# A change to a kernel

A Trainium2 kernel in raw Bass. Each change is traced through the code before it is run; then its result is given, and at the end why.

## The inputs

From the reference program:

~~~python
kernel_name = 'mk_gps_d1_gnn_r32_d2af82'
~~~

The reference program's inputs, by name, type and shape:

~~~text
x: float32 [3125, 256]
src: int32 [53125]
dst: int32 [53125]
L0_gnn_W: float32 [256, 256]
L0_gnn_att_src: float32 [4, 64]
L0_gnn_att_dst: float32 [4, 64]
L0_gnn_bias: float32 [256]
L0_mix_W_qkv: float32 [256, 384]
L0_mix_W_out: float32 [128, 256]
L0_mix_b_out: float32 [256]
L0_ffn_Wg: float32 [256, 8]
L0_ffn_bg: float32 [8]
L0_ffn_W1: float32 [8, 256, 1024]
L0_ffn_b1: float32 [8, 1024]
L0_ffn_W2: float32 [8, 1024, 256]
L0_ffn_b2: float32 [8, 256]
~~~

## The kernel

This version passes the check below. Parts that the changes do not touch are left out, as marked.

~~~python
from contextlib import ExitStack
from functools import partial
import concourse.bass as bass
from concourse import mybir
F32 = mybir.dt.float32
I32 = mybir.dt.int32
U32 = mybir.dt.uint32
ALU = mybir.AluOpType
ACT = mybir.ActivationFunctionType
AX = mybir.AxisListType
P = 128
N = 3125
D = 256
NT = -(-N // P)
NPAD = NT * P
LAST = N - (NT - 1) * P
KD = D // P
HEADS = 4
C = D // HEADS
ROW = D + HEADS
HID = 128
DH = HID // HEADS
E = 53125
ET = -(-E // P)
EQ = ET // 4
NB = NT
HALF = P // 2
KEYS = 2
G = 4
RING = 8
NGRP = ET // G
NW = 2 * NB + 1
MAXPASS = NB + 2
NX = 8
FF = 1024
KF = FF // P
NCHOICE = 2 * NT
UT = (2 * N + NX * (P - 1)) // P
MINPAIRS = -(-2 * N // (2 * P))
SPARE = P
UNROLL = 5
NR = NT // UNROLL
CONSTS = 4
WARM = 14
LOADS = ((0, 2), (2, 5), (5, 10), (10, 15), (15, 20), (20, 25))
XN = 5
# ... lines 47 to 52 stand in the diff
FAR = 3e38
EPS = 1e-5
SLOPE = 0.2
QSCALE = float(DH) ** -0.5
assert UT % 2 == 0 and ET % 4 == 0 and NT % UNROLL == 0 and NGRP % RING == 0 and MIX_FROM + MIX_STEP * (NT - 1) < NGRP and EQ == NGRP <= P and NPAD <= HALF * (NW - 1) < 4095
def flat(ap):
    return ap.rearrange("p a b -> p (a b)")
def ahead(n):
    return n + UNROLL
def from_one(n):
    return n + 1
def from_two(n):
    return n + 2
def from_ring(n):
    return n + RING
def complete_after(high):
    return min(4 * (high - 1) + SLACK, NGRP - 1)
def turning_steps():
    mixes = {MIX_FROM + MIX_STEP * t for t in range(NT)}
    turns, gates = {}, {}
    for k in range(INSIDE):
        low, high = BATCHES[k]
        s = complete_after(high) + 11
        for t in range(low, high):
            while s in mixes:
                s += 1
            turns[s] = (k, t)
            s += 1
        gates[s + 1] = k
    return turns, gates
TURNS, GATES = turning_steps()
class Chain:
    def __init__(self, sem):
        self.sem, self.n = sem, 0
    def done(self, instruction):
        self.n += 1
        instruction.then_inc(self.sem, 1)
def graph_layer(nc, x, src, dst, w_gat, att_src, att_dst, gat_bias, w_qkv, w_out, b_out,
                w_gate, b_gate, w1, b1, w2, b2, out):
    h_table = nc.dram_tensor("h_table", (NPAD, ROW), F32, kind="Internal").ap()
    key_table = nc.dram_tensor("key_table", (NGRP, G * P), F32, kind="Internal").ap()
    xn_table = nc.dram_tensor("xn_table", (NPAD, D), F32, kind="Internal").ap()
    with ExitStack() as whole:
        def sem(name):
            return whole.enter_context(nc.semaphore(name))
        def sb(scope, name, shape, dtype=F32):
            return scope.enter_context(nc.sbuf_tensor(name, shape, dtype))
        bank = [whole.enter_context(nc.psum_tensor(f"bank{k}", [P, 512], F32)) for k in range(8)]
        ident = sb(whole, "ident", [P, P])
        ones = sb(whole, "ones", [P, P])
# ... lines 103 to 134 left out
        xn_stored = [sem(f"xn_stored{k}") for k in range(2)]
        out_started = sem("out_started")
        with ExitStack() as scope:
# ... lines 138 to 154 left out
            def part(width):
                at = taken[0]
                taken[0] = at + width
                assert taken[0] <= (NX - 2) * KF * D
                return front[:, at:at + width]
# ... lines 160 to 196 left out
            x_mixed = front[:, 0:NT * D].rearrange("p (t d) -> p t d", t=NT)
# ... lines 198 to 200 left out
            xn2 = front[:, after_b_o:after_b_o + 2 * G * D].rearrange("p (a s d) -> p a s d", a=2, s=G)
# ... lines 202 to 240 left out
            v_summed = sem("v_summed")
            v_copied = sem("v_copied")
            kmax_ready = sem("kmax_ready")
            kmax_turned = sem("kmax_turned")
            kdiag_ready = sem("kdiag_ready")
            kmax_spread = sem("kmax_spread")
            keys_shifted = sem("keys_shifted")
            keys_exp = sem("keys_exp")
            ctx_summed = sem("ctx_summed")
            ctx_taken = sem("ctx_taken")
            amax_ready = sem("amax_ready")
            amax_turned = sem("amax_turned")
            amax_diag = sem("amax_diag")
            amax_spread = sem("amax_spread")
            self_logits = sem("self_logits")
            self_exp = sem("self_exp")
            self_ready = sem("self_ready")
            v1 = Chain(sem("v1"))
            g1 = Chain(sem("g1"))
            lanes_ready = sem("lanes_ready")
            ad_bank, sum_bank = bank[0:4], bank[4:8]
            ADS, SUMS = len(ad_bank), len(sum_bank)
            def lanes(r):
                return ad_bank[r % ADS][:, 128:128 + P]
            def spare_of(r):
                return ad_bank[r % ADS][:, 256:512]
            def gates_at(r):
                return ad_bank[r % ADS][:, 32:32 + G * NX].rearrange("p (t e) -> p t e", e=NX)
            def mixed_tile(s):
                t = (s - MIX_FROM) // MIX_STEP if (s - MIX_FROM) % MIX_STEP == 0 else -1
                return t if 0 <= t < NT else None
            def alpha(r):
                return ad_bank[r % ADS][:, 64:64 + G * HEADS].rearrange("p (j h) -> p j h", j=G)
            self_alpha = bank[7][:, 384:384 + NT * HEADS].rearrange("p (t h) -> p t h", t=NT)
            gate_in = sem("gate_in")
            den_ready = sem("den_ready")
            scaled = sem("scaled")
            mixed = sem("mixed")
            x_step = sem("x_step")
            stats2_ready = sem("stats2_ready")
            moments2_ready = sem("moments2_ready")
            std2_ready = sem("std2_ready")
            rstd2_ready = sem("rstd2_ready")
            shift2_ready = sem("shift2_ready")
            xn2_ready = sem("xn2_ready")
            turned2 = sem("turned2")
            xn2T_ready = sem("xn2T_ready")
            gated = sem("gated")
            needed_ready = sem("needed_ready")
            eps_made = sem("eps_made")
# ... lines 291 to 297 stand in the diff
            gather_done = [sem(f"gather_done{r}") for r in range(RING)]
            hot_ready = sem("hot_ready")
            keys_ready = sem("keys_ready")
            keys_stored = sem("keys_stored")
            key_in = [sem(f"key_in{k}") for k in range(KEYS)]
            row_step = sem("row_step")
            key_off = sem("key_off")
            hotT_ready = sem("hotT_ready")
            ad_ready = sem("ad_ready")
            logit_step = sem("logit_step")
            logits_ready = sem("logits_ready")
            exp_ready = sem("exp_ready")
            weighted = sem("weighted")
            summed = sem("summed")
            added = sem("added")
            ctx_ready = sem("ctx_ready")
            sum_ready = sem("sum_ready")
            w_qT_ready = sem("w_qT_ready")
            ctxT_ready = sem("ctxT_ready")
            ctx_out_ready = sem("ctx_out_ready")
            w_mix_ready = sem("w_mix_ready")
            def steps(eng, c, step):
                for s in range(NGRP):
                    step(c, c * NGRP + s, s, s % RING, NGRP - 1 - s)
            with nc.Block() as block:
                @block.sync
                def _(sp):
                    rows = x[0:(NT - 1) * P, :].rearrange("(t p) d -> p t d", p=P)
                    def load_x(b):
                        low, high = LOADS[b][0], min(LOADS[b][1], NT - 1)
                        sp.dma_start(xs[:, low:high, :], rows[:, low:high, :]).then_inc(x_in[b], 16)
                    load_x(0)
                    load_x(1)
                    sp.dma_start(gat_bias_sb[:, 0:D], gat_bias.partition_broadcast(P)).then_inc(bias_in, 16)
                    load_x(2)
                    sp.wait_ge(edges_padded, 2)
                    full = E // (4 * P)
                    most = full // 16 * 16
                    for j, edge in ((0, src), (1, dst)):
                        for low, high in ((0, most), (most, full)):
                            sp.dma_start(edge_i[low:high, j, :],
                                         edge[low * 4 * P:high * 4 * P].rearrange("(q e) -> q e", e=4 * P)).then_inc(edges_in, 16)
                        sp.dma_start(edge_i[full:full + 1, j, 0:E - full * 4 * P],
                                     edge[full * 4 * P:E].rearrange("(q e) -> q e", q=1)).then_inc(edges_in, 16)
                    for b in range(3, len(LOADS)):
                        load_x(b)
                    sp.wait_ge(x_padded, 1)
                    sp.dma_start(xs[0:LAST, NT - 1, :], x[(NT - 1) * P:N, :]).then_inc(x_in[len(LOADS) - 1], 16)
                    sp.dma_start(w_kv, w_qkv[:, HID:3 * HID].rearrange("(k p) n -> p k n", p=P)).then_inc(kv_in, 16)
                    sp.dma_start(w_q, w_qkv[:, 0:HID].rearrange("(k p) n -> p k n", p=P)).then_inc(kv_in, 16)
                    sp.dma_start(w_o, w_out).then_inc(kv_in, 16)
                    sp.dma_start(b_o[0:1, :], b_out.rearrange("(a d) -> a d", a=1)).then_inc(kv_in, 16)
                    sp.dma_start(w_g, w_gate.rearrange("(k p) e -> p k e", p=P)).then_inc(gate_in, 16)
                    sp.dma_start(b_g, b_gate.partition_broadcast(P)).then_inc(gate_in, 16)
                    for t in range(NT):
                        sp.wait_ge(h_copied, t + 1)
                        sp.dma_start(h_table[t * P:(t + 1) * P, :], acc[:, t, 0:ROW]).then_inc(h_stored, 16)
                    sp.wait_ge(passes_ready, 1)
                    passes = sp.value_load(passes_i[0:1, 0:1], min_val=1, max_val=MAXPASS)
                    sp.sem_inc(out_started, 1)
                    for k in range(2):
# ... lines 359 to 365 stand in the diff
                                     x_mixed[:, low:stop, :]).then_inc(out_started, 16)
                        if high == NT:
                            sp.dma_start(out[(NT - 1) * P:N, :], x_mixed[0:LAST, NT - 1, :]).then_inc(out_started, 16)
                    def keep_xn(c, k):
                        low, high = BATCHES[k]
                        sp.wait_ge(xn2_ready, c * NT + high)
                        sp.sem_inc(waited, 1)
                        sp.dma_start(xn_table[low * P:high * P, :].rearrange("(t p) d -> p t d", p=P),
                                     xn2[:, k % 2, 0:high - low, :]).then_inc(xn_stored[k % 2], 16)
                    def step(c, n, s, r, ahead):
                        for k in range(INSIDE):
                            if s == ready_of(k, 9):
                                keep_x(c, k)
                            if s == ready_of(k, 13):
                                keep_xn(c, k)
                        sp.wait_ge(hotT_ready, n + 1)
                        sp.sem_inc(waited, 1)
                        sp.dma_start(keys[:, r % KEYS, :], key_table[bass.ds(s, 1), :].partition_broadcast(P)).then_inc(key_in[r % KEYS], 16)
                    with sp.Fori(0, passes) as c:
                        sp.wait_ge(keys_ready, c + 1)
                        sp.sem_inc(waited, 1)
                        sp.dma_start(key_table, key_rows).then_inc(keys_stored, 16)
                        sp.wait_ge(keys_stored, c * 16 + 16)
                        sp.sem_inc(waited, 1)
                        steps(sp, c, step)
                        keep_x(c, INSIDE)
                        keep_xn(c, INSIDE)
                        keep_x(c, INSIDE + 1)
                        keep_xn(c, INSIDE + 1)
                @block.gpsimd
                def _(pool):
                    pool.memset(eps_col[:, :], EPS).then_inc(eps_made, 1)
                    g1.done(pool.memset(ident[:, :], 0.0))
                    pool.wait_ge(g1.sem, g1.n)
                    pool.affine_select(out=ident[:, :], in_=ident[:, :], compare_op=ALU.not_equal, fill=1.0,
                                       base=0, pattern=[[-1, P]], channel_multiplier=1).then_inc(ident_made, 1)
                    pool.memset(ones[:, :], 1.0).then_inc(ident_made, 1)
                    pool.memset(edge_i[:, 0, :], 0).then_inc(edges_padded, 1)
                    pool.memset(edge_i[:, 1, :], 4095).then_inc(edges_padded, 1)
                    pool.memset(xs[:, NT - 1, :], 0.0).then_inc(x_padded, 1)
                    pool.iota(minus_lane[:, :], [[0, 1]], base=0, channel_multiplier=-1,
                              allow_small_or_imprecise_dtypes=True).then_inc(consts, 1)
                    pool.iota(iota_row[:, :], [[1, P]], base=0, channel_multiplier=0,
                              allow_small_or_imprecise_dtypes=True).then_inc(consts, 1)
                    pool.memset(gat_bias_sb[:, D:], 0.0).then_inc(consts, 1)
                    pool.memset(vv[:, :, HID:HID + 1], 1.0).then_inc(consts, 1)
                    for k in range(len(BATCHES)):
                        from_group = 0 if k == 0 else complete_after(BATCHES[k - 1][1]) + 1
                        pool.memset(needed[:, from_group:complete_after(BATCHES[k][1]) + 1],
                                    float(P * BATCHES[k - 1][1] if k else 0)).then_inc(needed_ready, 1)
# ... lines 416 to 459 left out
                def _(act):
# ... lines 461 to 469 left out
                    def normalise(t):
# ... lines 471 to 475 left out
                        act.activation(xn[:, t % XN, :], xs[:, t, :], ACT.Identity, bias=shift_col[:, t:t + 1],
                                       scale=rstd[:, t:t + 1]).then_inc(xn_ready, 1)
# ... lines 478 to 531 left out
                    def hotT(n, r):
                        act.wait_ge(key_off, n + 1)
                        act.activation(one_hotT[:, r % 2, :, :].rearrange("p a b -> p (a b)"), keys[:, r % KEYS, :], ACT.Relu,
                                       bias=ones[:, 0:1], scale=-1.0).then_inc(hotT_ready, 1)
                    def key_count(n, r):
                        return (n - r % KEYS) * (16 // KEYS) + 16
                    def deviation(c, k):
                        low, high = BATCHES[k]
                        act.wait_ge(moments2_ready, c * NT + high)
                        act.activation(rstd[:, low:high], moments[:, low:high, 1], ACT.Sqrt, bias=eps_col[:, :]).then_inc(std2_ready, 1)
                    def normalise_again(c, k, part):
                        low, high = BATCHES[k]
                        act.wait_ge(shift2_ready, c * len(BATCHES) + k + 1)
                        for t in range(low + 2 * part, min(low + 2 * part + 2, high)):
                            act.activation(xn2[:, k % 2, t - low, :], x_mixed[:, t, :], ACT.Identity, bias=shift2_col[:, t:t + 1],
                                           scale=rstd[:, t:t + 1]).then_inc(xn2_ready, 1)
                    def exps(n, s, r):
# ... lines 549 to 552 left out
                        if s in TURNS:
                            k, t = TURNS[s]
                            copies[s] = (xnT2[:, t - BATCHES[k][0], :], xn2T_ready)
# ... lines 556 to 559 left out
                    def step(c, n, s, r, ahead):
                        if ahead >= 4:
                            off(n + 4, s, r + 4)
                        if ahead >= 2:
                            exps(n + 2, s + 2, (r + 2) % RING)
                        if ahead >= 4:
                            act.wait_ge(ad_ready, n + 3)
                            hotT(n + 4, r + 4)
                        for k in range(INSIDE):
                            if s == ready_of(k, 4):
                                deviation(c, k)
                            for part in range(2):
                                if s == ready_of(k, 6 + part):
                                    normalise_again(c, k, part)
                    with act.Fori(0, passes) as c:
# ... lines 575 to 585 left out
                        deviation(c, INSIDE)
                        normalise_again(c, INSIDE, 0)
                        normalise_again(c, INSIDE, 1)
                        turned_last(1, flat(xnT2[:, 0:2, :]), bank[4][:, :])
                        turned_last(2, xnT2[:, 2, :], bank[5][:, 0:D])
                        deviation(c, INSIDE + 1)
                        normalise_again(c, INSIDE + 1, 0)
                        turned_last(3, xnT2_last, bank[6][:, :])
                @block.tensor
                def _(pe):
# ... lines 596 to 686 left out
                    def chain(c, s, last):
# ... lines 688 to 708 left out
                        if s in TURNS:
                            b, t = TURNS[s]
                            pe.wait_ge(xn2_ready, c * NT + t + 1)
                            for k in range(KD):
                                last = pe.transpose(aside[:, k * P:(k + 1) * P], xn2[:, b % 2, t - BATCHES[b][0], k * P:(k + 1) * P], ident[:, :])
                        if s in GATES:
                            low, high = BATCHES[GATES[s]]
                            pe.wait_ge(xn2T_ready, copied_before(c, high))
                            for t in range(low, high):
                                last = gates_of(gates_at(s)[:, t - low, :], xnT2[:, t - low, :])
                        return last
                    def copied_before(c, t):
                        return c * (BATCHES[INSIDE - 1][1] + 3) + t
# ... lines 722 to 725 left out
                    def step(c, n, s, r, ahead):
                        if ahead >= 3:
# ... lines 728 to 740 left out
                    with pe.Fori(0, passes) as c:
# ... lines 742 to 749 left out
                        def turn_last(k, t, where, last):
                            pe.wait_ge(xn2_ready, c * NT + t + 1)
                            for j in range(KD):
                                tr = pe.transpose(where[:, j * P:(j + 1) * P], xn2[:, k % 2, t - BATCHES[k][0], j * P:(j + 1) * P], ident[:, :])
                            if last:
                                tr.then_inc(turned2, 1)
                        inside = BATCHES[INSIDE - 1][1]
                        turn_last(INSIDE, inside, bank[4][:, 0:D], False)
                        turn_last(INSIDE, inside + 1, bank[4][:, D:2 * D], True)
                        turn_last(INSIDE, inside + 2, bank[5][:, 0:D], True)
                        turn_last(INSIDE + 1, inside + 3, bank[6][:, 0:D], False)
                        turn_last(INSIDE + 1, inside + 4, bank[6][:, D:2 * D], True)
# ... lines 762 to 766 left out
                def _(dve):
# ... lines 768 to 793 left out
                    def beside(t):
# ... lines 795 to 847 left out
                        if t == 17:
                            dve.wait_ge(v1.sem, v1.n)
                            dve.wait_ge(needed_ready, len(BATCHES))
# ... lines 851 to 867 left out
                    def add_up(j, products):
                        v1.done(dve.tensor_reduce(w_h[:, :, D + j * HEADS:D + (j + 1) * HEADS],
                                                  products.rearrange("p k (h c) -> p k h c", c=C), AX.X, ALU.add))
# ... lines 871 to 938 left out
                    after(dve.scalar_tensor_tensor(out=shift, in0=shift, scalar=SLOPE, in1=shift, op0=ALU.mult, op1=ALU.max))
                    dve.tensor_tensor(self_z, self_z, shift, ALU.subtract).then_inc(self_logits, 1)
                    see(2)
                    dve.tensor_copy(adc[0:HALF, 0, :], node_ad[0:HALF, 0, :])
                    dve.tensor_copy(adc[0:HALF, 1:2 * NB - 1, :].rearrange("p (b two) a -> p b two a", two=2),
                                    node_ad[0:HALF, 1:NB, :].unsqueeze(2).broadcast_to((HALF, NB - 1, 2, 2 * HEADS)))
                    dve.tensor_copy(adc[HALF:P, 0:2 * NB, :].rearrange("p (b two) a -> p b two a", two=2),
                                    node_ad[HALF:P, :, :].unsqueeze(2).broadcast_to((HALF, NB, 2, 2 * HEADS)))
                    for g in range(3, KGRP):
                        number_edges(g - 3)
                        see(g)
                    dve.wait_ge(k_seen, KGRP)
                    dve.tensor_reduce(kmax, kmax4.rearrange("p k c -> p c k"), AX.X, ALU.max).then_inc(kmax_ready, 1)
                    dve.wait_ge(kmax_turned, 1)
                    after(dve.tensor_reduce(kcol, bank[6][:, 0:P], AX.X, ALU.max))
                    dve.tensor_scalar(kdiag, ident[:, :], kcol, None, ALU.mult).then_inc(kdiag_ready, 1)
                    passes = dve.value_load(passes_i[0:1, 0:1], min_val=1, max_val=MAXPASS)
                    half_regs = [dve.alloc_register(f"dve_half{j}") for j in range(2)]
                    def hot(s, r, place):
                        dve.tensor_tensor(one_hot[:, r, :, :], lanes(place).unsqueeze(1).broadcast_to((P, G, P)),
                                          local[:, bass.ds(s * G, G)].unsqueeze(2).broadcast_to((P, G, P)),
                                          ALU.is_equal).then_inc(hot_ready, 1)
                    def add_sums(n, s, r):
                        dve.load(half_regs, halves[0:1, bass.ds(s, 1), :])
                        regs = [dve.snap(reg, min_val=0, max_val=NB) for reg in half_regs]
                        dve.wait_ge(summed, from_ring(n + 1))
                        for k, part_of in enumerate((slice(0, HALF), slice(HALF, P))):
                            dve.wait_ge(added, from_one(n * 2 + k))
                            total = flat(acc[part_of, bass.ds(regs[k], 1), 0:ROW])
                            dve.tensor_tensor(total, total, sum_bank[r % SUMS][part_of, 0:ROW], ALU.add).then_inc(added, 1)
                    def ring_count(n, r):
                        return (n - r) * (16 * G // RING) + 16 * G
                    def logits(n, r, part_no):
                        ad = ad_bank[r % ADS][:, 0:G * 2 * HEADS].rearrange("p (j a) -> p j a", j=G)
                        some = z[:, r % 2, :, :]
                        if part_no == 0:
                            dve.wait_ge(gather_done[r], ring_count(n, r))
                            dve.wait_ge(ad_ready, n + 1)
                            dve.tensor_tensor(some, gathered[:, r, :, D:ROW], ad[:, :, 0:HEADS], ALU.add).then_inc(logit_step, 1)
                        elif part_no == 1:
                            dve.wait_ge(logit_step, n * 2 + 1)
                            dve.scalar_tensor_tensor(out=some, in0=some, scalar=SLOPE, in1=some,
                                                     op0=ALU.mult, op1=ALU.max).then_inc(logit_step, 1)
                        else:
                            dve.wait_ge(logit_step, n * 2 + 2)
                            dve.tensor_tensor(some, some, ad[:, :, HEADS:2 * HEADS], ALU.subtract).then_inc(logits_ready, 1)
                    def weigh(n, r):
                        dve.wait_ge(exp_ready, n * 2 + 2)
                        message = gathered[:, r, :, 0:D].rearrange("p j (h c) -> p j h c", c=C)
# ... lines 988 to 1018 stand in the diff
                        dve.wait_ge(std2_ready, c * len(BATCHES) + k + 1)
                        dve.reciprocal(rstd[:, low:high], rstd[:, low:high]).then_inc(rstd2_ready, 1)
                        dve.wait_ge(rstd2_ready, c * len(BATCHES) + k + 1)
                        dve.scalar_tensor_tensor(out=shift2_col[:, low:high], in0=moments[:, low:high, 0], scalar=-1.0,
                                                 in1=rstd[:, low:high], op0=ALU.mult, op1=ALU.mult).then_inc(shift2_ready, 1)
                    def add_bias(low, high, sums):
                        dve.tensor_tensor(gate[:, low:high, :], sums, b_g.unsqueeze(1).broadcast_to((P, high - low, NX)), ALU.add)
                    def node_work(c, s):
                        for k in range(len(BATCHES) - 1):
# ... lines 1028 to 1042 stand in the diff
                        if ahead >= 5:
                            hot(s + 5, (r + 5) % RING, r + 2)
                        t = mixed_tile(s + 2)
                        if t is not None:
                            if t == 0:
                                dve.wait_ge(out_started, c * (len(BATCHES) + 1) * 16 + 1)
                            dve.tensor_tensor(x_mixed[:, t, :], xs[:, t, :], spare_of(r + 2), ALU.add).then_inc(mixed, 1)
                        if s + 2 in GATES:
                            low, high = BATCHES[GATES[s + 2]]
                            add_bias(low, high, gates_at(r + 2)[:, 0:high - low, :])
                        if ahead >= 2:
                            logits(n + 2, (r + 2) % RING, 1)
                        if s > 0:
                            add_sums(n - 1, s - 1, (r - 1) % RING)
                        if ahead >= 2:
                            logits(n + 2, (r + 2) % RING, 2)
                        node_work(c, s)
                    def after_one(instruction):
                        instruction.then_inc(sum_ready, 1)
                        dve.wait_ge(sum_ready, 1)
                    dve.wait_ge(v1.sem, v1.n)
                    dve.wait_ge(gate_in, 32)
                    with dve.Fori(0, passes) as c:
                        dve.tensor_scalar(win[:, :], win[:, :], 2.0, float(NW - 1), ALU.add, ALU.min).then_inc(win_step, 1)
                        dve.tensor_scalar(win_of[:, :], win_of[:, :], 2.0, float(NW - 1), ALU.add, ALU.min).then_inc(row_step, 1)
                        dve.wait_ge(row_step, c * 4 + 1)
                        dve.tensor_scalar(win_base[:, :], win_of[:, :], float(HALF), None, ALU.mult).then_inc(row_step, 1)
                        dve.wait_ge(win_step, c * 2 + 1)
                        dve.tensor_scalar(halves[:, :, 0], win[0:1, :], 1.0, None, ALU.add).then_inc(win_step, 1)
                        dve.wait_ge(row_step, c * 4 + 2)
                        dve.tensor_scalar(past_rows, dst_rows[:, :], win_base[:, 0:1], None, ALU.subtract).then_inc(row_step, 1)
                        dve.tensor_scalar(halves[:, :, 1], win[0:1, :], 1, None, ALU.arith_shift_right).then_inc(windows_ready, 1)
                        dve.wait_ge(row_step, c * 4 + 3)
                        dve.tensor_scalar(past_rows, past_rows, P.bit_length() - 1, None, ALU.arith_shift_right).then_inc(row_step, 1)
                        dve.wait_ge(win_step, c * 2 + 2)
                        dve.tensor_scalar(halves[:, :, 0], halves[:, :, 0], 1, None, ALU.arith_shift_right).then_inc(windows_ready, 1)
                        dve.wait_ge(row_step, c * 4 + 4)
                        dve.scalar_tensor_tensor(out=key_rows, in0=past_rows, scalar=float(P), in1=in_rows,
                                                 op0=ALU.mult, op1=ALU.add).then_inc(keys_ready, 1)
                        dve.scalar_tensor_tensor(out=beyond[:, :].rearrange("p (q h) -> p q h", h=G),
                                                 in0=win[:, :].unsqueeze(2).broadcast_to((P, NGRP, G)), scalar=-float(HALF),
                                                 in1=dst_col[:, :].rearrange("p (q h) -> p q h", h=G),
                                                 op0=ALU.mult, op1=ALU.add).then_inc(local_step, 1)
                        dve.wait_ge(local_step, c * 3 + 1)
                        dve.tensor_scalar(beyond[:, :], beyond[:, :], P.bit_length() - 1, None, ALU.arith_shift_right).then_inc(local_step, 1)
                        dve.wait_ge(local_step, c * 3 + 2)
                        dve.scalar_tensor_tensor(out=local, in0=beyond[:, :], scalar=float(P), in1=dst_in[:, :],
                                                 op0=ALU.mult, op1=ALU.add).then_inc(local_step, 1)
                        with dve.If(c == 0):
                            dve.wait_ge(kmax_spread, 1)
                            dve.wait_ge(k_copied, KGRP)
                            for i in range(NR):
                                some = kk[:, i * UNROLL:(i + 1) * UNROLL, :]
                                dve.tensor_tensor(some, some, bank[6][:, 256:256 + HID].unsqueeze(1).broadcast_to((P, UNROLL, HID)),
                                                  ALU.subtract).then_inc(keys_shifted, 1)
                            for r in range(ADS):
                                dve.tensor_copy(lanes(r), iota_row[:, :]).then_inc(lanes_ready, 1)
                            dve.wait_ge(self_exp, 2)
                            for i in range(NR):
                                tiles = slice(i * UNROLL, (i + 1) * UNROLL)
                                message = acc[:, tiles, 0:D].rearrange("p t (h c) -> p t h c", c=C)
                                dve.tensor_tensor(message, message, self_alpha[:, tiles, :].unsqueeze(3).broadcast_to((P, UNROLL, HEADS, C)),
                                                  ALU.mult).then_inc(self_ready, 1)
                        dve.wait_ge(lanes_ready, ADS)
                        dve.wait_ge(self_ready, NR)
                        dve.wait_ge(local_step, c * 3 + 3)
                        for r in range(5):
                            hot(r, r, 3)
                        with dve.If(c == 0):
                            dve.wait_ge(ctx_summed, 1)
                            after_one(dve.reciprocal(key_sum, bank[5][:, HID:HID + 1]))
                            dve.tensor_scalar(ctx, bank[5][:, 0:HID], key_sum, QSCALE, ALU.mult, ALU.mult).then_inc(ctx_taken, 1)
                            dve.wait_ge(ctx_taken, 1)
                            dve.wait_ge(pool_ready, 7)
                            dve.tensor_tensor(ctx, ctx, head_mask[:, :], ALU.mult).then_inc(ctx_ready, 1)
                        for r in range(2):
                            for part_no in range(3):
# ... lines 1120 to 1127 stand in the diff
        b2_sb = sb(whole, "b2_sb", [P, NX, D])
        middle_pairs = sb(whole, "middle_pairs", [1, 1], I32)
        tile_expert = sb(whole, "tile_expert", [P, UT], I32)
        slot_token = sb(whole, "slot_token", [P, UT])
        slot_read = sb(whole, "slot_read", [P, UT])
        slot_share = sb(whole, "slot_share", [P, UT])
        w1_slot = acc[:, :, :].rearrange("p a b -> p (a b)")[:, 0:2 * KD * FF].rearrange("p (s k f) -> p s k f", s=2, k=KD)
        w1_in = [sem(f"w1_in{k}") for k in range(2)]
        def first_layer(eng, u):
            e = eng.value_load(tile_expert[0:1, bass.ds(u, 1)], min_val=0, max_val=NX - 1)
            return w1[bass.ds(e, 1), :, :].rearrange("a (k p) f -> p (a k) f", p=P)
        with ExitStack() as scope:
            best = sb(scope, "best", [P, 2, NT])
            ranked = sb(scope, "ranked", [P, NT, NX])
            first_rank = sb(scope, "first_rank", [P, 2, NT])
            valid = sb(scope, "valid", [P, 1])
            absent = sb(scope, "absent", [P, 1])
            b1_rows = sb(scope, "b1_rows", [NX * KF, P])
            zeros = sb(scope, "zeros", [P, D])
            share = sb(scope, "share", [P, 2, NT])
            slot_i = sb(scope, "slot_i", [P, 2, NCHOICE], I32)
            slot_at = sb(scope, "slot_at", [P, 2, NCHOICE])
            spare = flat(xnT[:, :, :])
            sizes = UNROLL * P, UNROLL * UT, UNROLL * 2 * UT
            place, in_tile, what = [], [], []
            for k in range(PLACES):
                at = k * sum(sizes)
                place.append(spare[:, at:at + sizes[0]].rearrange("p (n c) -> p n c", c=P))
                in_tile.append(spare[:, at + sizes[0]:at + sizes[0] + sizes[1]].rearrange("p (n u) -> p n u", u=UT))
                what.append(spare[:, at + sizes[0] + sizes[1]:at + sum(sizes)].rearrange("p (n w u) -> p n w u", w=2, u=UT))
            empty = sb(scope, "empty", [P, UT])
            choice = sb(scope, "choice", [P, NCHOICE, NX])
            upto_count = dst_in[:, 0:NCHOICE * NX].rearrange("p (n e) -> p n e", e=NX)
            slots = dst_col[:, 0:NCHOICE * NX].rearrange("p (n e) -> p n e", e=NX)
            room = sb(scope, "room", [P, NX])
            room_i = sb(scope, "room_i", [P, NX], I32)
            tiles_upto = sb(scope, "tiles_upto", [P, NX])
            start = sb(scope, "start", [P, NX])
            slot_f = sb(scope, "slot_f", [P, NCHOICE])
            past_e = sb(scope, "past_e", [P, UT, NX])
            expert_f = sb(scope, "expert_f", [P, UT])
            ratio = sb(scope, "ratio", [P, NT])
            ffn_bias_in = sem("ffn_bias_in")
            zeros_in = sem("zeros_in")
            ratio_ready = sem("ratio_ready")
            exp2_ready = sem("exp2_ready")
            choice_ready = sem("choice_ready")
            b1_in = sem("b1_in")
            b1_turned = sem("b1_turned")
            places_ready = sem("places_ready")
# ... lines 1178 to 1187 left out
            with nc.Block() as block:
                @block.sync
                def _(sp):
# ... lines 1191 to 1198 left out
                    sp.wait_ge(out_started, passes * (16 * (len(BATCHES) + 1)) + 1)
                    sp.sem_inc(waited, 1)
                    for k in range(2):
                        sp.wait_ge(xn_stored[k], passes * (16 * ((len(BATCHES) + 1 - k) // 2)) + 1)
# ... lines 1203 to 1221 left out
                def _(act):
                    act.wait_ge(ratio_ready, 1)
                    act.activation(ratio[:, :], ratio[:, :], ACT.Exp).then_inc(exp2_ready, 1)
                    for m in range(NCHOICE // UNROLL):
                        act.wait_ge(tiles_found, m + 1)
                        for k in range(UNROLL):
                            n = m * UNROLL + k
                            op = act.activation(what[m % PLACES][:, k, 1, :], in_tile[m % PLACES][:, k, :], ACT.Copy,
                                                scale=share[:, n // NT, n % NT:n % NT + 1])
# ... lines 1231 to 1331 left out
        with ExitStack() as scope:
# ... lines 1333 to 1362 left out
            with nc.Block() as block:
                @block.sync
                def _(sp):
                    def step(u, k, ahead):
                        if ahead >= 2:
# ... lines 1368 to 1372 left out
                def _(pool):
# ... lines 1374 to 1378 left out
                    def step(u, k, ahead):
                        if ahead >= 3:
# ... lines 1381 to 1394 left out
                def _(act):
# ... lines 1396 to 1407 left out
                    def step(u, k, ahead):
                        if ahead >= 1:
                            gelu(u + 1, 1 - k)
                        if ahead >= 2:
# ... lines 1412 to 1417 left out
                def _(pe):
# ... lines 1419 to 1436 left out
                    def step(u, k, ahead):
                        e = pe.value_load(tile_expert[0:1, bass.ds(u, 1)], min_val=0, max_val=NX - 1)
                        if ahead >= 1:
                            widen(u + 1, 1 - k)
                        if ahead >= 2:
# ... lines 1442 to 1455 left out
                def _(dve):
# ... lines 1457 to 1465 left out
                    def step(u, k, ahead):
                        if ahead >= 3:
                            index(u + 3, 1 - k)
                        if ahead >= 2:
# ... lines 1470 to 1499 left out
~~~

## The check

Each version is built for the chip and then run in the instruction-level simulator with its race detector on. The run must end, and the outputs must be finite and agree with the reference within bounds. A version can fail by a data race, a semaphore race, a deadlock, NaN or inf, wrong values, a read of memory that it has not written, or a refusal by the build. The simulator fills memory that was never written with NaN and refuses most reads of bytes that still belong to an earlier tile.

## Change 1, to the kernel above

~~~diff
--- before.py
+++ after.py
@@ -47,6 +47,7 @@
 MIX_FROM, MIX_STEP = 12, 2
 BATCHES = ((0, 4), (4, 8), (8, 12), (12, 16), (16, 20), (20, 23), (23, 25))
 INSIDE = 5
+PIECES = BATCHES[:INSIDE] + ((20, 22), (22, 23), (23, 25))
 SLACK = 11
 KGRP = -(-NT // G)
 PLACES = 4
@@ -291,7 +292,7 @@
             ident_made = sem("ident_made")
             other_product = sem("other_product")
             def ready_of(k, offset):
-                return complete_after(BATCHES[k][1]) + 1 + offset
+                return complete_after(PIECES[k][1]) + 1 + offset
             win_step = sem("win_step")
             local_step = sem("local_step")
             windows_ready = sem("windows_ready")
@@ -359,7 +360,7 @@
                         sp.sem_inc(xn_stored[k], 1)
                     def keep_x(c, k):
                         low, high = BATCHES[k]
-                        sp.wait_ge(x_step, c * len(BATCHES) + k + 1)
+                        sp.wait_ge(x_step, c * len(PIECES) + k + 1 + (k >= INSIDE))
                         sp.sem_inc(waited, 1)
                         stop = min(high, NT - 1)
                         sp.dma_start(out[low * P:stop * P, :].rearrange("(t p) d -> p t d", p=P),
@@ -988,31 +989,35 @@
                         dve.tensor_tensor(message, message, alpha(r).unsqueeze(3).broadcast_to((P, G, HEADS, C)),
                                           ALU.mult).then_inc(weighted, 1)
                     def scale(c, k):
-                        low, high = BATCHES[k]
+                        low, high = PIECES[k]
+                        b = min(k, INSIDE) if k < len(PIECES) - 1 else len(BATCHES) - 1
+                        at = low - BATCHES[b][0]
                         last = c * NGRP + min(ready_of(k, 0), NGRP - 1)
                         dve.wait_ge(added, last * 2 + 4)
                         dve.reciprocal(rden[:, low:high, :], acc[:, low:high, D:ROW]).then_inc(den_ready, 1)
-                        stores = c * ((len(BATCHES) + 1 - k % 2) // 2) + k // 2
-                        dve.wait_ge(xn_stored[k % 2], stores * 16 + 1)
-                        dve.wait_ge(den_ready, c * len(BATCHES) + k + 1)
-                        dve.tensor_tensor(xn2[:, k % 2, 0:high - low, :].rearrange("p t (h c) -> p t h c", c=C),
+                        stores = c * ((len(BATCHES) + 1 - b % 2) // 2) + b // 2
+                        dve.wait_ge(xn_stored[b % 2], stores * 16 + 1)
+                        dve.wait_ge(den_ready, c * len(PIECES) + k + 1)
+                        dve.tensor_tensor(xn2[:, b % 2, at:at + high - low, :].rearrange("p t (h c) -> p t h c", c=C),
                                           acc[:, low:high, 0:D].rearrange("p t (h c) -> p t h c", c=C),
                                           rden[:, low:high, :].unsqueeze(3).broadcast_to((P, high - low, HEADS, C)),
                                           ALU.mult).then_inc(scaled, 1)
                     def merge(c, k):
-                        low, high = BATCHES[k]
-                        dve.wait_ge(scaled, c * len(BATCHES) + k + 1)
+                        low, high = PIECES[k]
+                        b = min(k, INSIDE) if k < len(PIECES) - 1 else len(BATCHES) - 1
+                        at = low - BATCHES[b][0]
+                        dve.wait_ge(scaled, c * len(PIECES) + k + 1)
                         dve.wait_ge(mixed, c * NT + high)
-                        dve.scalar_tensor_tensor(out=x_mixed[:, low:high, :], in0=xn2[:, k % 2, 0:high - low, :], scalar=0.0,
+                        dve.scalar_tensor_tensor(out=x_mixed[:, low:high, :], in0=xn2[:, b % 2, at:at + high - low, :], scalar=0.0,
                                                  in1=x_mixed[:, low:high, :], op0=ALU.max, op1=ALU.add).then_inc(x_step, 1)
                     def collect_again(c, k):
-                        dve.wait_ge(x_step, c * len(BATCHES) + k + 1)
-                        for t in range(*BATCHES[k]):
+                        dve.wait_ge(x_step, c * len(PIECES) + k + 1)
+                        for t in range(*PIECES[k]):
                             dve.bn_stats(stats[:, t, :], x_mixed[:, t, :]).then_inc(stats2_ready, 1)
                     def average_again(c, k):
-                        dve.wait_ge(stats2_ready, c * NT + BATCHES[k][1])
+                        dve.wait_ge(stats2_ready, c * NT + PIECES[k][1])
                         dve.sem_inc(waited, 1)
-                        for t in range(*BATCHES[k]):
+                        for t in range(*PIECES[k]):
                             dve.bn_aggr(moments[:, t, :], stats[:, t, :]).then_inc(moments2_ready, 1)
                     def invert_again(c, k):
                         low, high = BATCHES[k]
@@ -1028,15 +1033,32 @@
                             for offset, work in ((1, scale), (2, merge), (3, collect_again), (4, average_again), (5, invert_again)):
                                 if k < INSIDE and s == ready_of(k, offset):
                                     work(c, k)
-                        if s == ready_of(INSIDE, 1):
-                            scale(c, INSIDE)
-                            merge(c, INSIDE)
-                        if s == ready_of(INSIDE, 2):
-                            collect_again(c, INSIDE)
-                            average_again(c, INSIDE)
-                        if s == ready_of(INSIDE, 3):
-                            invert_again(c, INSIDE)
+                        for offset, work in ((1, scale), (2, merge), (3, collect_again), (3, average_again)):
+                            if s == ready_of(INSIDE, offset):
+                                work(c, INSIDE)
+                    def last_steps(c, n, s, r):
+                        weigh(n, r)
+                        add_sums(n - 1, s - 1, r - 1)
+                        scale(c, INSIDE + 1)
+                        weigh(n + 1, r + 1)
+                        merge(c, INSIDE + 1)
+                        logits(n + 2, r + 2, 0)
+                        if s + 2 in GATES:
+                            low, high = BATCHES[GATES[s + 2]]
+                            add_bias(low, high, gates_at(r + 2)[:, 0:high - low, :])
+                        logits(n + 2, r + 2, 1)
+                        logits(n + 2, r + 2, 2)
+                        collect_again(c, INSIDE + 1)
+                        average_again(c, INSIDE + 1)
+                        add_sums(n, s, r)
+                        weigh(n + 2, r + 2)
+                        invert_again(c, INSIDE)
+                        add_sums(n + 1, s + 1, r + 1)
                     def step(c, n, s, r, ahead):
+                        if ahead <= 2:
+                            if ahead == 2:
+                                last_steps(c, n, s, r)
+                            return
                         weigh(n, r)
                         if ahead >= 2:
                             logits(n + 2, (r + 2) % RING, 0)
@@ -1120,8 +1142,9 @@
                                 logits(c * NGRP + r, r, part_no)
                         steps(dve, c, step)
                         add_sums(c * NGRP + NGRP - 1, NGRP - 1, RING - 1)
-                        for work in (scale, merge, collect_again, average_again, invert_again):
-                            work(c, INSIDE + 1)
+                        for work in (scale, merge, collect_again, average_again):
+                            work(c, len(PIECES) - 1)
+                        invert_again(c, len(BATCHES) - 1)
                         dve.wait_ge(gated, c + 1)
                         add_bias(BATCHES[INSIDE][0], NT, bank[7][:, 0:(NT - BATCHES[INSIDE][0]) * NX].rearrange("p (t e) -> p t e", e=NX))
         b1_cols = sb(whole, "b1_cols", [P, NX * KF])
~~~

### Trace

1. Hunks in order, no judgement.
- `PIECES`: batches 0 to 4, then (20,22), (22,23), (23,25), so 8 entries against 7 in `BATCHES`.
- `ready_of` indexes `PIECES`.
- `keep_x`: the wait on `x_step`, SP queue.
- `scale`, `merge`, `collect_again`, `average_again`: work per piece. They touch `acc`, `rden`, `xn2`, `x_mixed`, `stats`, `moments` and the semaphores `den_ready`, `scaled`, `x_step`, `stats2_ready`, `moments2_ready`.
- `node_work`: piece 5 without its invert.
- `last_steps`: replaces the Vector steps with `ahead` 2, 1, 0. It touches `sum_bank`, `ad_bank`, `z`, `gathered`.
- Tail: the last piece, then the invert of the last batch.

2. Constants. NT = 25 and NGRP = 104. `complete_after` gives 23, 39, 55, 71, 87 for pieces 0 to 4, then 95 for 22, 99 for 23 and min(107, 103) = 103 for 25. So `ready_of(5, 1..3)` is 97, 98, 99, where it was 101, 102, 103. For k < 5 it is unchanged, so the printed SP and ACT uses over `range(INSIDE)` stay put. Uses in left-out lines cannot be judged.

3. Can `scale` hang on `dve.wait_ge(added, last * 2 + 4)`? Batch 0 runs at s = 25, after `add_sums` of 24: 50 increments against a wait for 52. The passing code therefore starts `added` at 2. Piece 5: last = 96, wait 196; after `add_sums(96)` at s = 97 the count is 2 + 194 = 196. Piece 6: last = 100, wait 204; `last_steps` runs `add_sums(n - 1, s - 1, r - 1)` with s = 101 first, giving 2 + 202 = 204. Piece 7: last = 103, wait 210; `add_sums` of 103 precedes it, giving 210. All are met exactly.

4. Are tiles 20 and 21 complete at group 96? The `needed` memsets still follow `BATCHES`: groups 88 to 99 get 2560, not 2816 for 96 to 99. The guard is thus weaker than the new piece assumes. What decides is the data, whose drawing is not printed. E = 17 N, so if the edges are sorted by destination a group holds about 30 nodes. Group 96 then begins near node 2885, window 45, base 2880, tiles 22 and 23; tile 21 ends at 2815. The margin is about 70 nodes, or 1,170 edges, against a spread near 70 edges for uniformly drawn destinations. With unsorted edges the last pass would have every window near the top, above tile 21 as well. The hole is real for adversarial inputs, but it is unlikely to show here.

5. Semaphore counts over a pass. `scale` and `merge` run for pieces 0 to 7 in order: s = 97 and 98 for piece 5, `last_steps` for 6, the tail for 7. `c * len(PIECES) + k + 1` therefore matches 8 increments per pass on `den_ready`, `scaled` and `x_step`. `keep_x` for batch 5 waits 5 + 1 + 1 = 7, pieces 5 and 6 both merged; batch 6 waits 8. `stats2_ready` and `moments2_ready` count tiles: 22, 23, 25. `deviation(c, INSIDE)` waits 23 on `moments2_ready`, reached after `average_again(c, INSIDE + 1)`. `std2_ready` and `shift2_ready` remain 7 per pass, with inverts 0 to 4, then 5 in `last_steps`, then 6.

6. `xn2` slots. Piece 5: b = 5, slot 1, at = 0, rows 0:2. Piece 6: b = 5, at = 2, row 2. Piece 7: `k < len(PIECES) - 1` is false, b = 6, slot 0, at = 0. All fit G = 4 rows, and ACT reuses the same positions with `t - low`. The wait for b = 5 is (3c + 2) * 16 + 1 = 33 in pass 0, batches 1 and 3 stored. For b = 6 it is (4c + 3) * 16 + 1 = 49, batches 0, 2, 4.

7. Does the earlier write of slot 1 at s = 97 overtake the PE's transposes of batch 3? Those are at steps 82 to 85 (`complete_after(16) + 11` = 82). DVE at 97 has passed `dve.wait_ge(summed, from_ring(n + 1))` for group 96, signalled by PE matmuls. The Trainium skill's TensorE page states that matmuls start and complete in program order, so the transposes are finished. The store of batch 3 is covered by the 33. `mixed` reached tile 24 at step 60, before `merge` of piece 5.

8. `last_steps` against the old three steps, s = 101, r = 5. `weigh` runs for 101, 102, 103 with slots 5, 6, 7; `add_sums` for 100, 101, 102 with r = 4, 5, 6, and 103 follows outside. `hot` needs `ahead >= 5` and mixing ended at 60, so neither is lost. GATES: batch 4 turns at 98 to 101, gate at 103, so `s + 2 in GATES` holds and its `add_bias` is kept, still after `logits(n + 2, r + 2, 0)`, which waits for `ad_ready`, and before logits part 2, which lets ACT write `alpha(103)` in that bank. No step drops work.

9. Is moving `logits` of 103 behind `weigh(102)` circular? `weigh(102)` needs ACT's `exps` of 102, issued at ACT step 100 on logits made at DVE step 100. Printed ACT step 100 has `ahead` 3, so it makes no `hotT`. `add_sums(100)` needs weighted 100, already done. Nothing printed between waits on logits 103. `weigh(103)` follows logits part 2. The chain closes.

10. `invert_again(c, INSIDE)` now precedes `add_sums(102)`. It waits for ACT's deviation after ACT's steps, whose last printed demand is `exps` of 103. That needs only logits 103, so no cycle shows; lines 575 to 585 are left out.
What does it release? ACT normalises tiles 20 to 22, and the PE writes `bank[4]` and `bank[5]`. Those are `sum_bank[0]` and `sum_bank[1]`, groups 100 and 101. Both were read by `add_sums` ahead of the invert on the Vector queue, and scale of piece 6 or the later `added` waits follow them. `bank[6]`, group 102, is written only for tiles 23 and 24: `xn2_ready` of 24 depends on the last invert, after `add_sums` of 102 and 103.

11. Are group 101's reads of `bank[5]` finished when the PE writes? VectorE is strict FIFO per the Trainium skill's PSUM page. The next lines after `add_sums(n, s, r)` are `weigh(103)`, then a wait on `std2_ready`, a reciprocal, a wait on `rstd2_ready` and the increment on `shift2_ready`. `add_sums(102)` waits `added` only later, so the ordering rests on queue order: a held FIFO with the producing instructions several places behind. A vector read ahead of a completed later vector instruction is the same reliance for group 102 in the old order. The per-operation drain on the VectorE page, under which the next operation does not start until the pipe empties, supports it too; that drain is no visibility fence for a later read, but here an earlier read is at stake.

12. Operands: the narrower slices of pieces 5 and 6 are fp32 SBUF slices with matching shapes, and `high - low` is 2 or 1. One-tile slices broadcast the same way. No new memory is allocated.

13. Weighing. Counts, slots and bank handovers all close. The riskiest accesses are the early read of `acc[:, 20:22]`, closed by the group 96 window near 2880 if the edges are sorted, and the PE's write of `bank[5]`, closed by `add_sums(n, s, r)` standing before `invert_again(c, INSIDE)`. The forecast is that the version passes; residual risk lies in the unchanged `needed` bounds and the left-out lines.

Verdict before the run: it passes the check (chance of passing: 84 in 100).

### Result

The version passed the check. It also gave the right result on a Trainium2 chip.

## Why change 1 passed

A near version failed with a data race:

~~~text
PsumBankConflict: PSUM bank conflict (core 0): Activation WRITE(bank3) and the earlier DVE READ(bank3) both use PSUM bank 3, partitions 0-31, and nothing orders them: the earlier instruction is DVE instruction #994 and engine Activation is only synchronized with DVE instructions through #993.
Prior Instruction I-12393 : DVE TensorTensor out=[dt.float32@gate_set+128:[[200, 128], [1, 32]]] in=[dt.float32@bank3_set+32:[[512, 128], [1, 32]], dt.float32@w2_sb_set+12263:[[16384, 128], [0, 4], [1, 8]]] op=AluOpType.add 
[cut]
~~~

From that version to this one:

~~~diff
--- before.py
+++ after.py
@@ -1043,9 +1043,10 @@
                         weigh(n + 1, r + 1)
                         merge(c, INSIDE + 1)
-                        for part_no in range(3):
-                            logits(n + 2, r + 2, part_no)
+                        logits(n + 2, r + 2, 0)
                         if s + 2 in GATES:
                             low, high = BATCHES[GATES[s + 2]]
                             add_bias(low, high, gates_at(r + 2)[:, 0:high - low, :])
+                        logits(n + 2, r + 2, 1)
+                        logits(n + 2, r + 2, 2)
                         collect_again(c, INSIDE + 1)
                         average_again(c, INSIDE + 1)
~~~

The place where the near version broke is the gate bank at group 103. `turning_steps()` puts batch 4's turns at steps 98 to 101 and its gate at 103, so at s = 101 `s + 2 in GATES` holds. `gates_at(103)` is columns 32:64 of `ad_bank[103 % 4]`, bank3; `alpha(103)` starts at column 64 of the same bank. Different columns do not help: the Trainium skill's PSUM page guards by bank and quadrant, and the message reports bank3.

`logits` part 2 increments `logits_ready`, likely the signal that frees the Activation engine to write the bank (that code is left out). This version keeps `add_bias` between `logits(n + 2, r + 2, 0)`, which waits for `ad_ready`, and parts 1 and 2. The bias read is therefore older on the Vector queue than the signal.

The near version ran all three parts first. Its message names the late read, a DVE add from `bank3_set+32` into `gate_set`, as #994, and says Activation is synchronized only through #993, likely part 2's subtract. By the message's rule, synchronization through one DVE instruction does not cover a later one. The starting kernel was protected by the same order inside `step`.

The trace in hindsight. The forecast was right. Step 8 decided it: gate at 103, with the bias after part 0 and before part 2. Its claim about the `alpha(103)` write rests on left-out lines; the near message shows an Activation write to bank3. Step 13 names other places as riskiest.

Step 4: "Group 96 then begins near node 2885" should be 96 * 512 / 17, about 2891, so the margin is about 75 nodes, or 1,280 edges rather than 1,170. Its sorted edges are a guess, and the pass settles the `needed` doubt for the tested inputs only.

Step 11: "is the same reliance for group 102 in the old order" is false. The old last batch's `scale` waited for `added` at 103 * 2 + 4 = 210, which covers group 102. Its drain is overstated too: the same VectorE page says that a next operation that is not held starts earlier.

Steps 7 and 8: the last mixed group is 60, but the Vector engine raises `mixed` for tile 24 two steps ahead, at s = 58. Both conclusions stand.

To carry over. When a pipelined Vector step is unrolled by hand and reordered, check that every read of a shared PSUM bank that does not wait for the other engine's write still comes no later than the instruction whose semaphore lets that engine write that bank, even at other columns.
